# A change to a kernel

A Trainium2 kernel in raw Bass. Each change is traced through the code before it is run; then its result is given, and at the end why.

## The inputs

From the reference program:

~~~python
kernel_name = 'mk_hybrid_d1_jaxref_r8_972ff3'
~~~

The reference program's inputs, by name, type and shape:

~~~text
L0_attn_a_query: float32 [4, 512, 128]
L0_attn_a_W_qkv: float32 [384, 128]
L0_attn_a_b_qkv: float32 [384]
L0_attn_a_W_out: float32 [128, 128]
L0_attn_a_b_out: float32 [128]
L0_attn_a_weight_q: float32 [16, 3, 8]
L0_attn_a_weight_v: float32 [16, 3, 8]
L0_attn_b_Wq: float32 [128, 128]
L0_attn_b_bq: float32 [128]
L0_attn_b_Wk: float32 [128, 128]
L0_attn_b_bk: float32 [128]
L0_attn_b_Wv: float32 [128, 128]
L0_attn_b_bv: float32 [128]
L0_attn_b_Wo: float32 [128, 128]
L0_attn_b_bo: float32 [128]
L0_attn_b_Ws: float32 [16, 128]
L0_attn_b_bs: float32 [16]
L0_ffn_Wg: float32 [128, 8]
L0_ffn_W1: float32 [8, 128, 256]
L0_ffn_W2: float32 [8, 256, 128]
~~~

## The kernel

This version passes the check below. Parts that the changes do not touch are left out, as marked.

~~~python
from contextlib import ExitStack
import concourse.bass as bass
from concourse import mybir
F32 = mybir.dt.float32
F16 = mybir.dt.float16
BF16 = mybir.dt.bfloat16
ALU = mybir.AluOpType
ACT = mybir.ActivationFunctionType
AX_X = mybir.AxisListType.X
P = 128
B, L, D = 4, 512, 128
T = L // P
H, DH = 16, 8
GROUPS, HG = 4, 4
E, HID = 8, 256
HALVES = HID // P
N_GLOBAL = 64
K_TOP = L // 4
# ... lines 19 to 30 left out
UNITS = HG * T + HG + HG // 2
# ... lines 32 to 36 left out
NG = B * GROUPS
class Steps:
    def __init__(self, eng, sem):
        self.eng, self.sem, self.n = eng, sem, 0
    def link(self, ins):
        self.n += 1
        ins.then_inc(self.sem, 1)
        self.eng.wait_ge(self.sem, self.n)
# ... lines 45 to 64 left out
FIRST_ROUNDS = {(2, 4): 1, (2, 5): 1, (2, 6): 2, (3, 0): 2, (3, 1): 2, (3, 2): 2, (3, 3): 2, (3, 4): 1, (3, 5): 2, (3, 6): 1}
FIRST_SCORES = {(3, 4): range(0, 3), (3, 5): range(3, 6), (3, 6): range(6, 9), (3, 7): range(9, 12)}
# ... lines 67 to 72 stand in the diff
    for g in range(NG):
        order += [("qk", g + 2)] * (g + 2 < NG)
# ... lines 75 to 80 stand in the diff
    order += [("norm", NG - 1)] + [("tail", B - 1, k) for k in range(4)]
    uses = {}
    for u in order:
        uses[u] = len(uses)
# ... lines 85 to 90 stand in the diff
    with ctx:
        def sb(name, shape, dt=F32):
            return ctx.enter_context(nc.sbuf_tensor(name, shape, dt))
# ... lines 94 to 97 left out
        HAAR = sb("HAAR", [P, P])
        HINV = sb("HINV", [P, P])
# ... lines 100 to 116 stand in the diff
        IOTA = sb("IOTA", [P, P], BF16)
        TIE = sb("TIE", [P, E, E])
# ... lines 119 to 123 left out
        X = sb("X", [P, B * T, D])
        XNT_ALL = sb("XNT_ALL", [P, B * L])
# ... lines 126 to 132 stand in the diff
        RSTD = {n: sb(f"RSTD_{n}", [P, T]) for n in "agct"}
        XN = {n: sb(f"XN_{n}", [P, T, D]) for n in "agct"}
        XB = [sb(f"XB{n}", [P, T, D]) for n in range(2)]
        HXT = sb("HXT", [P, L])
        QS = sb("QS", [P, L])
        VS = sb("VS", [P, L])
        PR = sb("PR", [P, L])
        CS = sb("CS", [P, L])
        GM = sb("GM", [P, T])
        GL = sb("GL", [P, T, E])
        GE = sb("GE", [P, T, E])
        GP = sb("GP", [P, T, E])
        GT = sb("GT", [P, T, E, E])
        GQ = sb("GQ", [P, T, E, E])
        GR = sb("GR", [P, T, E])
# ... lines 148 to 156 left out
        VGZ = [sb(f"VGZ{n}", [P, H, SLOT]) for n in range(2)]
        OH = [sb(f"OH{n}", [P, HG, T, P], BF16) for n in range(2)]
# ... lines 159 to 167 stand in the diff
        RELU = PT[0:4]
        HID_T = [PT[4:6], PT[6:8]]
# ... lines 170 to 178 stand in the diff
        OUT_BANK = BANK[0]
# ... lines 180 to 185 stand in the diff
            g_mv g_rstd g_xn g_t g_t_s g_logit g_sub g_exp g_comb
            c_mv c_rstd c_xn c_t c_t_s c_qkv c_stored
# ... lines 188 to 197 stand in the diff
        def spread_done(g):
            return 16 * HG * (g // 2 + 1)
        def full(*use):
            return USES[use] + 1
        def free(*use):
            return USES[use]
        def seq(b):
            return slice(b * T, (b + 1) * T)
        def cols(b, t=None):
# ... lines 207 to 212 stand in the diff
            return BANK[6] if w == 0 else BANK[1]
        def sel_columns(w):
# ... lines 215 to 219 left out
        def _(sp):
            sp.dma_start(X[:, seq(0), :], x[:, seq(0), :]).then_inc(S["x0_in"], 16)
            for dst, src in ((HAAR[:, :], haar), (WQV[:, :], w_qv),
                             (CHAN[:, :], chan), (ROW[:, :], rows), (WOUT[:, :], w_out),
                             (HINV[:, :], haar_inv), (IDENT[:, :], ident), (WG[:, :], w_gate),
                             (TIE[:, :, :], tie)):
# ... lines 226 to 236 stand in the diff
                    sp.dma_start(KZ[g % 3][i][r, lo:hi], KALL[g % 2][r, lo:hi]).then_inc(done, 16)
            for g in range(NG):
                sp.wait_ge(S["misc_free"], free("qk", g) + 1)
                sp.wait_ge(S["heads_zero"], 3)
# ... lines 241 to 249 stand in the diff
            steps = Steps(pool, S["pool_step"])
            link = steps.link
            def rstd(n, b):
                pool.wait_ge(S[n + "_mv"], b + 1)
                link(nc.gpsimd.tensor_scalar(VE[n][:, :], MV[n][:, :, 1], LN_EPS, None, ALU.add))
                nc.gpsimd.tensor_tensor(RSTD[n][:, :], VE[n][:, :], HALF[:, :], ALU.pow).then_inc(S[n + "_rstd"], 1)
# ... lines 256 to 274 left out
                nc.gpsimd.tensor_tensor(kst[:, :, :, DH:2 * DH], k, kst[:, :, :, 0:DH], ALU.subtract).then_inc(S["stack"], 1)
            def values(b):
# ... lines 277 to 288 left out
                pair = vgz[:, :, :].rearrange("p (m two) c -> p m two c", two=2)
                link(nc.gpsimd.tensor_copy(pair[0:64, :, 0, 2 * PART:2 * PART + DH], even))
                nc.gpsimd.tensor_copy(pair[64:128, :, 1, 2 * PART:2 * PART + DH], odd).then_inc(S["stack_v"], 1)
                pool.wait_ge(S["stack_v"], b + 1)
            def onehot(g):
                if g >= 2:
                    pool.wait_ge(S["misc_full"], full("kv", g - 2))
# ... lines 296 to 300 left out
            def attended(g):
                pool.wait_ge(S["misc_free"], free("norm", g) + 1)
                link(nc.gpsimd.tensor_tensor(SUM2[:, :, :], NRM[:, :, 0, :], NRM[:, :, 1, :], ALU.add))
                c = g % GROUPS * HG * DH
                o = AT[:, :, c:c + HG * DH].rearrange("p t (i d) -> p t i d", i=HG)
# ... lines 306 to 311 stand in the diff
            pool.wait_ge(S["x0_in"], 16)
# ... lines 313 to 320 left out
            for v32, vgz in zip(V32, VGZ):
                nc.gpsimd.memset(v32[:, :, :, DH:DH + 1], 1.0)
                pair = vgz[:, :, :].rearrange("p (m two) c -> p m two c", two=2)
# ... lines 324 to 351 left out
            for g in range(NG):
# ... lines 353 to 357 left out
                if g == SEL_GROUP:
                    attended(g - 1)
                    pool.wait_ge(S["misc_free"], free("pos") + 1)
# ... lines 361 to 364 left out
                if g % GROUPS == 0 and 2 <= b + 1 < B:
# ... lines 366 to 373 stand in the diff
                if s == 0:
                    act.wait_ge(S["a_haar"], a + 1)
                    nc.scalar.copy(HXT[:, :], A_BANK[0][:, :]).then_inc(S["a_haar_s"], 1)
                elif s == 1:
                    for n, dst in enumerate((QS, VS)):
                        act.wait_ge(S["a_qv"], 2 * a + n + 1)
                        src = A_BANK[1 + n][:, :].rearrange("p (t c) -> p t c", t=T)
# ... lines 381 to 383 left out
                        nc.scalar.copy(dv[:, :, c:P], src[:, :, c:P]).then_inc(S["a_qv_s"], 1)
# ... lines 385 to 393 left out
            def c_step(s, c):
                if s == 2:
                    act.wait_ge(S["c_t"], c + 1)
                    bank = C_BANK if c < B - 1 else BANK[0]
                    nc.scalar.copy(XNT_ALL[:, cols(c)], bank[:, :]).then_inc(S["c_t_s"], 1)
# ... lines 399 to 404 left out
            def tail(b, k):
                if k == 0:
                    act.wait_ge(S["misc_full"], full("tail", b, 0))
                    nc.scalar.activation(ATT[:, :], MISC[:, :], ACT.Copy, scale=1.0 / 3.0).then_inc(S["misc_free"], 1)
# ... lines 409 to 414 stand in the diff
            def ffn(f, beside):
                s = F[f]
                def hidden(n):
                    for hh in range(HALVES):
                        u = n * HALVES + hh
                        act.wait_ge(s["up"], u + 1)
                        if n >= 2:
                            act.wait_ge(s["square_act" if hh else "square"], n - 1)
                        nc.scalar.activation(RELU[u % 4][:, :], UP_BANK[hh][:, :], ACT.Relu).then_inc(s["relu"], 1)
                    if n >= 2:
                        act.wait_ge(s["down"], n - 1)
                    act.wait_ge(s["relu"], u)
                    nc.scalar.activation(HID_T[n % 2][0][:, :], RELU[(u - 1) % 4][:, :], ACT.Square).then_inc(s["square"], 1)
                    act.wait_ge(s["relu"], u + 1)
                    nc.scalar.activation(HID_T[n % 2][1][:, :], RELU[u % 4][:, :], ACT.Square).then_inc(s["square_act"], 1)
                hidden(0)
                for n in range(B * E):
                    if n + 1 < B * E:
                        hidden(n + 1)
                    beside(*divmod(n, E))
            def zero(dst):
# ... lines 436 to 441 stand in the diff
            zero(V32[0][:].rearrange("p t h c -> p (t h c)"))
# ... lines 443 to 452 left out
            def queries_qk(g):
                act.wait_ge(S["misc_full"], full("qk", g))
# ... lines 455 to 487 left out
            def probability(g, u):
# ... lines 489 to 493 left out
                lo, hi = key_range(r) if r < T else (0, T)
# ... lines 495 to 514 left out
            for g in range(NG):
                b = g // GROUPS + 1
                for u in range(UNITS):
# ... lines 518 to 534 left out
                    if u == TAIL_AT + 1:
                        for k in tail_in(g):
                            tail(g // GROUPS - 1, k)
                    if u == AGAIN_AT and g + 1 < NG:
# ... lines 539 to 550 stand in the diff
            link = steps.link
            def stats(n, b):
# ... lines 553 to 557 left out
                last.then_inc(S[n + "_mv"], 1)
            def normalize(n, b, to=None):
# ... lines 560 to 573 stand in the diff
                link(nc.vector.tensor_tensor(GP[:, :, :], GE[:, :, :], GM[:, :].unsqueeze(2).to_broadcast([P, T, E]), ALU.mult))
                mine = GP[:, :, :].unsqueeze(3).to_broadcast([P, T, E, E])
                other = GP[:, :, :].unsqueeze(2).to_broadcast([P, T, E, E])
                nc.vector.tensor_tensor(GT[:, :, :, :], other, mine, ALU.is_gt)
                link(nc.vector.tensor_tensor(GQ[:, :, :, :], other, mine, ALU.is_equal))
                link(nc.vector.tensor_tensor(GQ[:, :, :, :], GQ[:, :, :, :], TIE[:, :, :].unsqueeze(1).to_broadcast([P, T, E, E]), ALU.mult))
                link(nc.vector.tensor_tensor(GT[:, :, :, :], GT[:, :, :, :], GQ[:, :, :, :], ALU.add))
                link(nc.vector.reduce_sum(GR[:, :, :], GT[:, :, :, :], AX_X))
                link(nc.vector.scalar_tensor_tensor(out=GL[:, :, :], in0=GR[:, :, :], scalar=2.0, in1=GP[:, :, :],
                                                    op0=ALU.is_lt, op1=ALU.mult))
# ... lines 584 to 591 stand in the diff
                    q, v, pr = (z[:, :].rearrange("p (t c) -> p t c", t=T) for z in (QS, VS, PR))
# ... lines 593 to 599 left out
                elif s == 3:
                    dve.wait_ge(S["a_back"], a + 1)
                    dve.wait_ge(S["a_xb"], a + 1)
                    nc.vector.tensor_tensor(X[:, seq(a), :], A_BANK[1][:, :].rearrange("p (t d) -> p t d", t=T),
                                            XB[a % 2][:, :, :], ALU.add).then_inc(S["a_x1"], 1)
# ... lines 605 to 613 left out
            def c_step(s, c):
# ... lines 615 to 624 left out
                elif s == 3 + T:
                    dve.wait_ge(S["c_qkv"], (c + 1) * (T + 1))
                    nc.vector.tensor_tensor(VG[64:128, c, :], c_bank(c, T)[64:128, 0:D], ROW[64:128, 3 * D:4 * D],
                                            ALU.add).then_inc(S["c_stored"], 1)
            def tail(b, k):
                if k == 1:
                    dve.wait_ge(S["misc_full"], full("tail", b, 1))
                    dve.wait_ge(S["t_xb"], b + 1)
                    nc.vector.tensor_tensor(X[:, seq(b), :], MISC[:, :].rearrange("p (t d) -> p t d", t=T), XB[b % 2][:, :, :],
                                            ALU.add).then_inc(S["misc_free"], 1)
                    dve.wait_ge(S["misc_free"], free("tail", b, 1) + 1)
                    stats("t", b)
                elif k == 2:
                    normalize("t", b)
# ... lines 639 to 644 stand in the diff
                s = F[f]
                for n in range(B * E):
                    b, e = divmod(n, E)
                    before(b, e)
                    dve.wait_ge(s["down"], n + 1)
                    if e:
                        dve.wait_ge(s["acc"], n)
                    for t in range(T):
                        xt = X[:, b * T + t, :]
                        last = nc.vector.scalar_tensor_tensor(out=xt, in0=DOWN_BANK[n % 2][:, t * P:(t + 1) * P],
                                                              scalar=COMB[:, b * T + t, e:e + 1], in1=xt,
                                                              op0=ALU.mult, op1=ALU.add)
                    last.then_inc(s["acc"], 1)
                    after(b, e)
            taken = [0, 0]
            def rounds(w, halves):
                sc, sw, m8 = SC[0:ROWS_SEL, :], SW[0:ROWS_SEL, :], M8[0:ROWS_SEL, :]
                for n in range(taken[w], taken[w] + halves):
                    if n == 0:
                        dve.wait_ge(S["sel_score_s"], w + 1)
                    src = sc if n < 2 else sw
# ... lines 666 to 686 left out
            def maximum(g, w):
# ... lines 688 to 691 left out
                if t < T:
                    lo, hi = key_range(t)
# ... lines 694 to 742 left out
            def first_after(b, e):
                if b + 2 < B and e == 5:
# ... lines 745 to 750 stand in the diff
                    mask(0)
            ffn(0, first_before, first_after)
            c_step(0, B - 1)
            dve.wait_ge(S["sel_t"], 1)
            marks(BANK[1]).then_inc(S["sel_t_s"], 1)
            maxima(range(12, 14))
            dve.wait_ge(S["sel_pos"], 1)
            places(0, BANK[2]).then_inc(S["sel_done"], 1)
# ... lines 759 to 776 left out
            for g in range(NG):
                b = g // GROUPS - 1
                for u in range(UNITS):
                    maxima(scored_beside(g, u))
                    if (g, u) in MORE_ROUNDS:
# ... lines 782 to 787 stand in the diff
                    if (g, u) == (SEL_GROUP, POS_AT + 1):
                        dve.wait_ge(S["misc_full"], full("pos"))
                        places(1, MISC).then_inc(S["misc_free"], 1)
# ... lines 791 to 798 left out
                    if u == TAIL_AT + 1:
                        for k in tail_in(g):
                            if k != 2:
# ... lines 802 to 818 stand in the diff
            def transposes(dst, src):
                for t in range(T):
                    last = nc.tensor.transpose(dst[:, t * P:(t + 1) * P], src[:, t, :], IDENT[:, :])
                return last
# ... lines 823 to 876 left out
            def tail(b, k):
                pe.wait_ge(S["misc_free"], free("tail", b, k))
                if k == 0:
                    pe.wait_ge(S["att_done"], (b + 1) * GROUPS)
                    last = transposes(MISC, AT)
                elif k == 1:
                    for t in range(T):
# ... lines 884 to 893 stand in the diff
                    last = nc.tensor.transpose(dst[:, t * P:(t + 1) * P], src[:, t, c:c + HG, :].rearrange("p h c -> p (h c)"),
                                               IDH[:, :])
                return last
            def transpose_qk(g):
                pe.wait_ge(S["stack"], g // GROUPS + 1)
                pe.wait_ge(S["misc_free"], free("qk", g))
                transpose_stack(MISC16[:, 0:L], QST[g // GROUPS % 2], g)
                transpose_stack(MISC16[:, L:2 * L], KST[g // GROUPS % 2], g).then_inc(S["misc_full"], 1)
            def ffn(f, beside, next_batch):
                s = F[f]
                def up(n):
                    b, e = divmod(n, E)
                    for hh in range(HALVES):
                        u = n * HALVES + hh
                        if n:
                            pe.wait_ge(s["relu"], u - 1)
                        mm(UP_BANK[hh][:, :], W1[:, e, hh * P:(hh + 1) * P], XNT_ALL[:, cols(b)],
                           start=True, stop=True).then_inc(s["up"], 1)
# ... lines 912 to 954 left out
            def p1(g, w):
# ... lines 956 to 961 left out
                if t < T:
# ... lines 963 to 965 left out
                    lo, hi = key_range(t)
                    last = mm(bank[:, 0:(hi - lo) * P], q[:, t * P:(t + 1) * P], k[:, lo * P:hi * P], start=True, stop=True)
                else:
                    if w == HG * T + HG:
                        pe.wait_ge(TOP_KEYS_IN[g % 2], spread_done(g))
                    first, n = (KS0, K_TOP) if t == T else (KG0, N_GLOBAL)
# ... lines 972 to 974 left out
            def p2(g, r, n):
# ... lines 976 to 979 left out
                if r < T:
                    lo, hi = key_range(r)
                    first = True
                    for side, q in ((0, r - 1), (1, r + 1)):
                        if lo <= q < hi:
                            mm(bank[:, (q - lo) * P:(q - lo + 1) * P], IDB[:, :], BANDK[:, side, :],
                               start=first, stop=False, skip_group_check=True)
                            first = False
# ... lines 988 to 996 left out
            def pv(g, r):
                count = HG // 2 if r == T + 1 else HG
# ... lines 999 to 1098 left out
            for g in range(NG):
                for u in range(UNITS):
# ... lines 1101 to 1112 left out
                    if (g, u) == (SEL_GROUP, SEL_AT):
                        pe.wait_ge(S["sel_mask"], 2)
                        pe.wait_ge(S["misc_free"], free("sel"))
# ... lines 1116 to 1121 stand in the diff
                    if u == KV_AT and g + 2 < NG:
                        gather_kv(g + 2)
                    if u == TAIL_AT:
                        for k in tail_in(g):
                            tail(g // GROUPS - 1, k)
# ... lines 1127 to 1142 stand in the diff
    from concourse.bass_utils import run_bass_kernel_spmd
    a = {n: np.asarray(v) for n, v in inputs.items()}
    A, M, W = "L0_attn_a_", "L0_attn_b_", "L0_ffn_"
# ... lines 1146 to 1158 left out
    row = np.concatenate([a[A + "b_out"], a[M + "bq"], a[M + "bk"], a[M + "bv"], a[M + "bo"]])
# ... lines 1160 to 1162 left out
    for level, first in ((3, 0), (3, 16), (2, 32), (1, 64)):
# ... lines 1164 to 1197 left out
~~~

## The check

Each version is built for the chip and then run in the instruction-level simulator with its race detector on. The run must end, and the outputs must be finite and agree with the reference within bounds. A version can fail by a data race, a semaphore race, a deadlock, NaN or inf, wrong values, a read of memory that it has not written, or a refusal by the build. The simulator fills memory that was never written with NaN and refuses most reads of bytes that still belong to an earlier tile. The race detector takes semaphore waits and drains, with what follows from them, as order. Queue order serves between TensorE's matmuls and transposes, except in the row-tile case below; on another engine it does not order a compute instruction's write after an earlier compute instruction's read, whatever the distance. It also counts as data races, when nothing orders them, two engines on one PSUM bank and 32-partition quadrant, reads included; two matmuls from different row tiles of one tiling mode into one bank and quadrant; and two Pool instructions in which different Q7 cores both read or both write the same 16 partitions, the cores being counted from each operand's start partition. A wait on an engine's compute instruction covers its earlier compute instructions. Most reads of SBUF or PSUM bytes last written under another tensor's name are refused, padding included.

## Change 1, to the kernel above

~~~diff
--- before.py
+++ after.py
@@ -67,6 +67,18 @@
 ZERO_AT = {(0, 3): (1, 0), (0, 4): (1, 1), (0, 7): (1, 2), (1, 0): (1, 3), (1, 3): (2, 0), (1, 4): (2, 1), (1, 7): (2, 2),
            (2, 0): (2, 3), (2, 4): (0, 0), (2, 6): (0, 1), (2, 7): (0, 2), (3, 0): (0, 3)}
 MORE_ROUNDS = {(g, u) for g in range(5) for u in range(1, 22, 3)} - {(4, 13), (4, 16), (4, 19)}
+WAVE = 2
+JT = WAVE * T
+NT = (2 * JT * P + E * (P - 1)) // P
+REGION = JT * P
+SLOTS = E * REGION + P
+ROW_W = D + 2
+UNUSED = 4096
+IN_RING, Y_RING = 8, 4
+DENSE = (B - WAVE) * E
+TWO_TILES = 11
+ROUTE_AT, TABLE_AT = 11, 17
+SUM_AT = {14: 0, 15: 1}
 SEL_GROUP, SEL_AT, POS_AT = 5, 7, 11
 def shared_bank_uses():
     order = [("qk", 0), ("qk", 1), ("kv", 0), ("again", 0), ("kv", 1)]
@@ -75,6 +87,7 @@
         order += [("sel",)] * (g == SEL_GROUP)
         order += [("norm", g - 1)] * (g > 0)
         order += [("pos",)] * (g == SEL_GROUP)
+        order += [("route", routed(g))] * (routed(g) is not None)
         order += [("kv", g + 2)] * (g + 2 < NG)
         order += [("tail", g // GROUPS - 1, k) for k in tail_in(g)]
         order += [("again", g + 1)] * (g + 1 < NG)
@@ -85,6 +98,14 @@
     return uses
 def tail_in(g):
     return (g % GROUPS,) if g >= GROUPS else ()
+def routed(g):
+    return g // GROUPS - 2 if g % GROUPS == 0 and g // GROUPS - 2 in range(WAVE) else None
+def tile_steps(m):
+    first = 2 * min(m, TWO_TILES) + max(m - TWO_TILES, 0)
+    count = 2 if m < TWO_TILES else 1
+    return [i for i in range(first, first + count) if i < NT]
+def slot_count(slot):
+    return len(range(slot, NT, Y_RING))
 def build(nc, x, w_qv, w_out, haar, haar_inv, chan, rows, w_gate, w1, w2, w_qkv, w_s, w_o,
           ident, band_q, band_k, tri, iota, tie, kshift, out):
     ctx = ExitStack()
@@ -100,17 +121,19 @@
         CHAN = sb("CHAN", [P, 10])
         ROW = sb("ROW", [P, 5 * D])
         WG = sb("WG", [P, E])
-        W1 = sb("W1", [P, E, HID])
-        W2 = sb("W2", [P, E, HALVES, D])
+        W12 = sb("W12", [P, E + 1, HID + HALVES * D])
+        W1 = W12[:, 0:E, 0:HID]
+        W2 = W12[:, 0:E, HID:].rearrange("p e (h d) -> p e h d", h=HALVES)
         WQKV = sb("WQKV", [P, 3 * D])
         WS = sb("WS", [P, SLOT])
         WO = sb("WO", [P, D])
         IDENT = sb("IDENT", [P, P])
         BANDQ = sb("BANDQ", [P, 3 * P])
         BANDK = sb("BANDK", [P, 2, P], BF16)
-        BANDK32 = sb("BANDK32", [P, 2 * P])
-        TRI32 = sb("TRI32", [P, 2 * P])
-        IOTA32 = sb("IOTA32", [P, P])
+        POS = sb("POS", [P, T, P])
+        BANDK32, TRI32 = (POS[:, 2 * n:2 * n + 2, :].rearrange("p t s -> p (t s)") for n in range(2))
+        SUM2 = sb("SUM2", [P, T * HG, DH])
+        IOTA32 = SUM2[:, :, :].rearrange("p n d -> p (n d)")
         IDB = sb("IDB", [P, P], BF16)
         IDH = sb("IDH", [P, P], F16)
         TRI = sb("TRI", [P, 2, P], BF16)
@@ -126,7 +149,6 @@
         COMB = sb("COMB", [P, B * T, E])
         QKV = sb("QKV", [P, B * T, 3 * D])
         VG = sb("VG", [P, B, D])
-        POS = sb("POS", [P, T, P])
         STAT = {n: sb(f"STAT_{n}", [P, T, 6]) for n in "agct"}
         MV = {n: sb(f"MV_{n}", [P, T, 2]) for n in "agct"}
         VE = {n: sb(f"VE_{n}", [P, T]) for n in "agct"}
@@ -159,9 +181,9 @@
         QT1 = [sb(f"QT1{n}", [P, L], F16) for n in range(2)]
         QT2 = [sb(f"QT2{n}", [P, L], F16) for n in range(2)]
         KALL = [sb(f"KALL{n}", [P, KW], F16) for n in range(2)]
+        KZ_LATER = [[sb(f"KZ{n}{i}", [P, L]) for i in range(HG)] for n in "BC"]
         KZ = [[r[:, :].bitcast(F16) for r in (QS, VS, PR, HXT)],
-              [sb(f"KZB{i}", [P, L])[:, :].bitcast(F16) for i in range(HG)],
-              [sb(f"KZC{i}", [P, L])[:, :].bitcast(F16) for i in range(HG)]]
+              *([r[:, :].bitcast(F16) for r in later] for later in KZ_LATER)]
         VSEL = [sb(f"VSEL{n}", [P, HG, SLOT]) for n in range(3)]
         JUNK = [XN[n][:, :, :].rearrange("p t d -> p (t d)") for n in "ac"]
         PT = [sb(f"PT{n}", [P, L]) for n in range(PT_RING)]
@@ -170,9 +192,34 @@
         OS = sb("OS", [P, L])
         RD = sb("RD", [P, T * HG, 3])
         NRM = sb("NRM", [P, T * HG, 3, DH])
-        SUM2 = sb("SUM2", [P, T * HG, DH])
         AT = sb("AT", [P, T, D])
         ATT = CS
+        U32 = mybir.dt.uint32
+        MSK = sb("MSK", [P, JT, E], BF16)
+        IDX = sb("IDX", [P, 2, JT], U32)
+        IDY = sb("IDY", [P, Y_RING], U32)
+        PIDX = sb("PIDX", [P, 1])
+        EBASE = sb("EBASE", [P, E])
+        K128 = sb("K128", [P, JT])
+        TILEI = sb("TILEI", [P, NT])
+        TABLE = sb("TABLE", [P, NT], mybir.dt.int32)
+        small = XN["g"][:, :, :].rearrange("p t d -> p (t d)")
+        GW, GK, GS = (small[:, n * T * E:(n + 1) * T * E].rearrange("p (t e) -> p t e", t=T) for n in range(3))
+        NTE, FIRST, LAST, COUNT = (small[:, P + n * E:P + (n + 1) * E] for n in range(4))
+        TE, TS = (small[:, 2 * P + n * NT:2 * P + (n + 1) * NT] for n in range(2))
+        QKV_A, QKV_B = (QKV[:, n * JT:(n + 1) * JT, :].rearrange("p n c -> p (n c)") for n in range(2))
+        XROW = QKV_A[:, 0:2 * JT * ROW_W].rearrange("p (k j c) -> p k j c", k=2, j=JT)
+        QKV_A = QKV_A[:, 2 * JT * ROW_W:]
+        YST = [QKV_A[:, n * D:(n + 1) * D] for n in range(Y_RING)]
+        XTS = [QKV_A[:, (Y_RING + n) * P:(Y_RING + n + 1) * P] for n in range(2)]
+        XT_IN = [QKV_B[:, n * ROW_W:(n + 1) * ROW_W] for n in range(IN_RING)]
+        QKV_B = QKV_B[:, IN_RING * ROW_W:]
+        TR = [QKV_B[:, n * HID:(n + 1) * HID] for n in range(2)]
+        TH = [QKV_B[:, (2 + n) * HID:(3 + n) * HID] for n in range(2)]
+        WST = [*KZ_LATER[0], *KZ_LATER[1]]
+        YB = [[r[:, :].rearrange("p (t d) -> p t d", t=T) for r in pair] for pair in ((QS, VS), (PR, HXT))]
+        XS = nc.dram_tensor("xs", [SLOTS, ROW_W], F32)
+        YT = nc.dram_tensor("yt", [2 * JT * P, D], F32)
         BANK = [ctx.enter_context(nc.psum_tensor(f"BANK{n}", [P, 512], F32)) for n in range(8)]
         UP_BANK, DOWN_BANK = BANK[0:2], BANK[2:4]
         A_BANK, C_BANK = BANK[4:7], BANK[7]
@@ -180,6 +227,7 @@
         P2_BANK = BANK[1:4]
         P1_BANK = BANK[4:7]
         MISC = BANK[7]
+        T_BANK, U_BANK, D_BANK = BANK[4], BANK[5:7], BANK[3]
         MISC16 = MISC[:, :].bitcast(F16)
         names = """x0_in x_in first_in rest_in bias_ready consts_ready
             a_mv a_rstd a_xn a_haar a_haar_s a_qv a_qv_s a_prod a_coef a_coef_s a_back a_xb a_x1
@@ -188,10 +236,16 @@
             sel_score sel_score_s sel_mask sel_t sel_t_s sel_pos sel_done
             zero_ready act_zero1 act_zero2 heads_zero keys_in0 keys_in1 top_keys_in0 top_keys_in1 stack stack_hi value_hi stack_v onehot onehot_dve p1_done max_done
             misc_full misc_free p2_done exp_done pv_done out_s att_done
+            g_twice r_mask r_idx r_table zeroed scattered
+            tile_in0 tile_in1 tile_in2 tile_in3 tile_in4 tile_in5 tile_in6 tile_in7 tile_t tile_xt tile_up tile_relu tile_sq tile_down tile_y
+            y_out0 y_out1 y_out2 y_out3 y_in0 y_in1 x_sum
             t_xb t_mv t_rstd t_xn t_exp t_comb stored dve_step pool_step""".split()
         S = {n: sem(n) for n in names}
         F = [{n: sem(f"ffn{f}_{n}") for n in ("up", "relu", "square", "square_act", "down", "acc")}
              for f in range(2)]
+        TILE_IN = [S[f"tile_in{n}"] for n in range(IN_RING)]
+        Y_OUT = [S[f"y_out{n}"] for n in range(Y_RING)]
+        Y_IN = [S["y_in0"], S["y_in1"]]
         KEYS_IN = [S["keys_in0"], S["keys_in1"]]
         TOP_KEYS_IN = [S["top_keys_in0"], S["top_keys_in1"]]
         USES = shared_bank_uses()
@@ -207,6 +261,8 @@
             return slice(b * L, (b + 1) * L) if t is None else slice(b * L + t * P, b * L + (t + 1) * P)
         def c_bank(c, t):
             return C_BANK if c < B - 1 else BANK[3 if t % 2 == 0 else 0]
+        def t_norm(b, t):
+            return XROW[:, 0, b * T + t, 0:D] if b < WAVE else XN["t"][:, t, :]
         def c_norm(c):
             return XN["c"] if c < B - 1 else XN["t"]
         def score_bank(w):
@@ -226,11 +282,15 @@
                 sp.dma_start(dst, src).then_inc(S["first_in"], 16)
             for b in range(1, B):
                 sp.dma_start(X[:, seq(b), :], x[:, seq(b), :]).then_inc(S["x_in"], 16)
-            for dst, src in ((W1[:, :, :], w1), (W2[:, :, :, :], w2), (WQKV[:, :], w_qkv),
+            for dst, src in ((W1, w1), (W2, w2), (WQKV[:, :], w_qkv),
                              (BANDK32[:, :], band_k), (TRI32[:, :], tri), (IOTA32[:, :], iota),
                              (WS[:, :], w_s), (WO[:, :], w_o), (BANDQ[:, :], band_q),
                              (KSH[:, :], kshift)):
                 sp.dma_start(dst, src).then_inc(S["rest_in"], 16)
+            sp.wait_ge(S["act_zero1"], 1)
+            per, reps = SLOTS * ROW_W // P, 25
+            sp.dma_start(XS[:, :].rearrange("r c -> (r c)").rearrange("(p k n) -> p k n", p=P, k=reps),
+                         W12[:, E, 0:per // reps].unsqueeze(1).to_broadcast([P, reps, per // reps])).then_inc(S["zeroed"], 16)
             def spread(g, lo, hi, done):
                 for i in range(HG):
                     r = slice(32 * i, 32 * i + 32)
@@ -241,9 +301,38 @@
                 spread(g, 0, KS0, KEYS_IN[g % 2])
                 sp.wait_ge(S["misc_free"], free("kv", g) + 1)
                 spread(g, KS0, KW, TOP_KEYS_IN[g % 2])
-            for b in range(B):
-                sp.wait_ge(F[1]["acc"], b * E + E)
+            sp.wait_ge(S["r_table"], 1)
+            sp.wait_ge(S["scattered"], 16 * 2 * JT)
+            sp.wait_ge(S["stack"], B)
+            sp.wait_ge(S["stack_v"], B)
+            sp.wait_ge(S["p2_done"], (NG - 2) * UNITS)
+            for n in range(NT):
+                slot = n % IN_RING
+                row = sp.value_load(TABLE[0:1, n:n + 1], min_val=0, max_val=E * JT)
+                if n == HG:
+                    sp.wait_ge(S["p2_done"], (NG - 1) * UNITS)
+                if n >= IN_RING:
+                    sp.wait_ge(S["tile_y"], n - IN_RING + 1)
+                sp.dma_start(XT_IN[slot], XS[:, :].rearrange("(r p) c -> p r c", p=P)[:, bass.DynSlice(row, 1), :]
+                             .rearrange("p r c -> p (r c)")).then_inc(TILE_IN[slot], 16)
+                sp.dma_start(WST[slot][:, :], W12[:, bass.DynSlice(row // JT, 1), :].rearrange("p e c -> p (e c)")
+                             ).then_inc(TILE_IN[slot], 16)
+            def store(b):
                 sp.dma_start(out[:, seq(b), :], X[:, seq(b), :]).then_inc(S["stored"], 16)
+            sp.wait_ge(F[1]["acc"], E)
+            store(WAVE)
+            sp.wait_ge(S["p2_done"], NG * UNITS)
+            for slot in range(Y_RING):
+                sp.wait_ge(Y_OUT[slot], 16 * slot_count(slot))
+            for b in range(WAVE):
+                for k in range(2):
+                    first = k * JT * P + b * L
+                    sp.dma_start(YB[b][k], YT[first:first + L, :].rearrange("(t p) d -> p t d", p=P)).then_inc(Y_IN[b], 16)
+            for b in range(WAVE):
+                sp.wait_ge(S["x_sum"], b + 1)
+                store(b)
+            sp.wait_ge(F[1]["acc"], DENSE)
+            store(B - 1)
             sp.wait_ge(S["stored"], 16 * B)
         @block.gpsimd
         def _(pool):
@@ -306,6 +395,21 @@
                 two = SUM2[:, :, :].rearrange("p (t i) d -> p t i d", t=T)
                 third = NRM[:, :, 2, :].rearrange("p (t i) d -> p t i d", t=T)
                 nc.gpsimd.tensor_tensor(o, two, third, ALU.add).then_inc(S["att_done"], 1)
+            def scatter(b, n):
+                j, k = b * T + n // 2, n % 2
+                if n == 0:
+                    pool.wait_ge(S["zeroed"], 16)
+                    pool.wait_ge(S["r_idx"], b + 1)
+                    pool.wait_ge(S["g_twice"], b + 1)
+                nc.gpsimd.indirect_dma_start(
+                    XS[:, :], bass.IndirectOffsetOnAxis(ap=IDX[:, k, j:j + 1], axis=0), XROW[:, k, j, :], None,
+                    bounds_check=SLOTS - 1, oob_is_err=False).then_inc(S["scattered"], 16)
+            def tile_out(n):
+                slot = n % Y_RING
+                pool.wait_ge(S["tile_y"], n + 1)
+                nc.gpsimd.indirect_dma_start(
+                    YT[:, :], bass.IndirectOffsetOnAxis(ap=IDY[:, slot:slot + 1], axis=0), YST[slot], None,
+                    bounds_check=2 * JT * P - 1, oob_is_err=False).then_inc(Y_OUT[slot], 16)
             nc.gpsimd.memset(ZERO[:, :], 0.0).then_inc(S["zero_ready"], 1)
             link(nc.gpsimd.memset(HALF[:, :], -0.5))
             rstd("a", 0)
@@ -366,8 +470,16 @@
                     stacks(b + 1)
                 if g % GROUPS == 1 and 2 <= b + 1 < B:
                     values(b + 1)
+                for a in range(WAVE):
+                    lo = T * (g - GROUPS * a - 2 * GROUPS - 2 + a)
+                    if 0 <= lo < 2 * T:
+                        for n in range(lo, lo + T):
+                            scatter(a, n)
             attended(NG - 1)
-            rstd("t", B - 1)
+            for n in range(NT):
+                tile_out(n)
+                if n == 5:
+                    rstd("t", B - 1)
         @block.scalar
         def _(act):
             def a_step(s, a):
@@ -409,6 +521,9 @@
                 elif k == 2:
                     act.wait_ge(S["misc_full"], full("tail", b, 2))
                     nc.scalar.copy(XNT_ALL[:, cols(b)], MISC[:, :]).then_inc(S["misc_free"], 1)
+                    if b < WAVE:
+                        j = slice(b * T, (b + 1) * T)
+                        nc.scalar.copy(XROW[:, 1, j, 0:D], XROW[:, 0, j, 0:D]).then_inc(S["g_twice"], 1)
             def t_exp(b):
                 act.wait_ge(S["misc_free"], free("tail", b, 3) + 1)
                 nc.scalar.activation(GE[:, :, :], GL[:, :, :], ACT.Exp).then_inc(S["t_exp"], 1)
@@ -436,6 +551,7 @@
                 n = dst.shape[1]
                 return nc.scalar.copy(dst, ZERO[:, 0:1].to_broadcast([P, n]))
             act.wait_ge(S["zero_ready"], 1)
+            zero(W12[:, E, :])
             for st in (*QST, *KST):
                 last = zero(st[:].rearrange("p t h c -> p (t h c)").bitcast(F32))
             last.then_inc(S["act_zero1"], 1)
@@ -539,12 +655,48 @@
                         transposed_again(g + 1)
             outputs(NG - 1)
             t_exp(B - 2)
-            def last_beside(b, e):
-                if b == 0 and e in (1, 4):
-                    tail(B - 1, 0 if e == 1 else 2)
-                if b == 0 and e == 5:
+            def tile_copy(n):
+                act.wait_ge(S["tile_t"], n + 1)
+                nc.scalar.copy(XTS[n % 2], T_BANK[:, 0:P]).then_inc(S["tile_xt"], 1)
+            def tile_hidden(n):
+                act.wait_ge(S["tile_up"], n + 1)
+                nc.scalar.activation(TR[n % 2], U_BANK[n % 2][:, 0:HID], ACT.Relu).then_inc(S["tile_relu"], 1)
+                if n >= 2:
+                    act.wait_ge(S["tile_down"], n - 1)
+                act.wait_ge(S["tile_relu"], n + 1)
+                nc.scalar.activation(TH[n % 2], TR[n % 2], ACT.Square).then_inc(S["tile_sq"], 1)
+            def tile_step(i):
+                if i + 1 < NT:
+                    tile_copy(i + 1)
+                tile_hidden(i)
+            s = F[1]
+            def hidden(n):
+                for hh in range(HALVES):
+                    u = n * HALVES + hh
+                    act.wait_ge(s["up"], u + 1)
+                    if n >= 2:
+                        act.wait_ge(s["square_act" if hh else "square"], n - 1)
+                    nc.scalar.activation(RELU[u % 4][:, :], UP_BANK[hh][:, :], ACT.Relu).then_inc(s["relu"], 1)
+                if n >= 2:
+                    act.wait_ge(s["down"], n - 1)
+                act.wait_ge(s["relu"], u)
+                nc.scalar.activation(HID_T[n % 2][0][:, :], RELU[(u - 1) % 4][:, :], ACT.Square).then_inc(s["square"], 1)
+                act.wait_ge(s["relu"], u + 1)
+                nc.scalar.activation(HID_T[n % 2][1][:, :], RELU[u % 4][:, :], ACT.Square).then_inc(s["square_act"], 1)
+            tile_copy(0)
+            hidden(0)
+            for m in range(DENSE):
+                steps = tile_steps(m)
+                for i in steps[0:1]:
+                    tile_step(i)
+                if m + 1 < DENSE:
+                    hidden(m + 1)
+                if m in (1, 4):
+                    tail(B - 1, 0 if m == 1 else 2)
+                if m == 5:
                     t_exp(B - 1)
-            ffn(1, last_beside)
+                for i in steps[1:]:
+                    tile_step(i)
         @block.vector
         def _(dve):
             steps = Steps(dve, S["dve_step"])
@@ -560,14 +712,15 @@
                 dve.wait_ge(S[n + "_rstd"], b + 1)
                 to = to or XN[n]
                 for t in range(T):
-                    last = nc.vector.tensor_scalar(to[:, t, :], X[:, b * T + t, :], MV[n][:, t, 0:1],
+                    dst = t_norm(b, t) if n == "t" else to[:, t, :]
+                    last = nc.vector.tensor_scalar(dst, X[:, b * T + t, :], MV[n][:, t, 0:1],
                                                    RSTD[n][:, t:t + 1], ALU.subtract, ALU.mult)
                 last.then_inc(S[n + "_xn"], 1)
             def gate_differences(logits, done):
                 link(nc.vector.reduce_max(GM[:, :], logits, AX_X))
                 nc.vector.tensor_tensor(GL[:, :, :], logits, GM[:, :].unsqueeze(2).to_broadcast([P, T, E]),
                                         ALU.subtract).then_inc(done, 1)
-            def gate(n, b):
+            def ranks(n, b):
                 dve.wait_ge(S[n + "_exp"], b + 1)
                 link(nc.vector.reduce_sum(GM[:, :], GE[:, :, :], AX_X))
                 link(nc.vector.reciprocal(GM[:, :], GM[:, :]))
@@ -584,8 +737,79 @@
                 link(nc.vector.reduce_sum(GM[:, :], GL[:, :, :], AX_X))
                 link(nc.vector.tensor_scalar(GM[:, :], GM[:, :], 1e-8, None, ALU.add))
                 link(nc.vector.reciprocal(GM[:, :], GM[:, :]))
-                nc.vector.tensor_tensor(COMB[:, seq(b), :], GL[:, :, :], GM[:, :].unsqueeze(2).to_broadcast([P, T, E]),
-                                        ALU.mult).then_inc(S[n + "_comb"], 1)
+            def weights(dst):
+                return nc.vector.tensor_tensor(dst, GL[:, :, :], GM[:, :].unsqueeze(2).to_broadcast([P, T, E]), ALU.mult)
+            def gate(n, b):
+                ranks(n, b)
+                weights(COMB[:, seq(b), :]).then_inc(S[n + "_comb"], 1)
+            def choices(b):
+                j = slice(b * T, (b + 1) * T)
+                ranks("t", b)
+                nc.vector.tensor_scalar(MSK[:, j, :], GR[:, :, :], 2.0, None, ALU.is_lt).then_inc(S["r_mask"], 1)
+                link(weights(GW))
+                for k in range(2):
+                    link(nc.vector.scalar_tensor_tensor(out=GK, in0=GR[:, :, :], scalar=float(k), in1=GW,
+                                                        op0=ALU.is_equal, op1=ALU.mult))
+                    link(nc.vector.reduce_sum(XROW[:, k, j, D], GK, AX_X))
+            def slots(b):
+                j = slice(b * T, (b + 1) * T)
+                dve.wait_ge(S["misc_full"], full("route", b))
+                if b == WAVE - 1:
+                    link(nc.vector.tensor_copy(COUNT, MISC[:, T * E:T * E + E]))
+                nc.vector.tensor_tensor(GS, MISC[:, 0:T * E].rearrange("p (t e) -> p t e", t=T),
+                                        EBASE[:, :].unsqueeze(1).to_broadcast([P, T, E]), ALU.add).then_inc(S["misc_free"], 1)
+                dve.wait_ge(S["misc_free"], free("route", b) + 1)
+                for k in range(2):
+                    link(nc.vector.scalar_tensor_tensor(out=GK, in0=GR[:, :, :], scalar=float(k), in1=GS,
+                                                        op0=ALU.is_equal, op1=ALU.mult))
+                    with nc.allow_low_precision(reason="row numbers, whole and below 2 ** 24"):
+                        last = nc.vector.reduce_sum(IDX[:, k, j], GK, AX_X)
+                    if k == 0:
+                        link(last)
+                last.then_inc(S["r_idx"], 1)
+            def table():
+                many = GT[:, :, :, :].rearrange("p t e f -> p (t e f)")[:, 0:E * JT].rearrange("p (e k) -> p e k", e=E)
+                begun = GQ[:, :, :, :].rearrange("p t e f -> p (t e f)")[:, 0:NT * E].rearrange("p (n e) -> p n e", e=E)
+                link(nc.vector.tensor_tensor(many, COUNT.unsqueeze(2).to_broadcast([P, E, JT]),
+                                             K128[:, :].unsqueeze(1).to_broadcast([P, E, JT]), ALU.is_gt))
+                link(nc.vector.reduce_sum(NTE, many, AX_X))
+                link(nc.vector.tensor_tensor(many, TIE[:, :, :], NTE.unsqueeze(1).to_broadcast([P, E, E]), ALU.mult))
+                link(nc.vector.reduce_sum(FIRST, many, AX_X))
+                link(nc.vector.tensor_tensor(LAST, FIRST, NTE, ALU.add))
+                link(nc.vector.tensor_tensor(begun, TILEI[:, :].unsqueeze(2).to_broadcast([P, NT, E]),
+                                             LAST.unsqueeze(1).to_broadcast([P, NT, E]), ALU.is_ge))
+                link(nc.vector.reduce_sum(TE, begun, AX_X))
+                link(nc.vector.tensor_tensor(begun, begun, NTE.unsqueeze(1).to_broadcast([P, NT, E]), ALU.mult))
+                link(nc.vector.reduce_sum(TS, begun, AX_X))
+                link(nc.vector.tensor_tensor(TS, TILEI[:, :], TS, ALU.subtract))
+                link(nc.vector.scalar_tensor_tensor(out=TS, in0=TE, scalar=float(JT), in1=TS, op0=ALU.mult, op1=ALU.add))
+                nc.vector.tensor_scalar(TABLE[:, :], TS, float(E * JT), None, ALU.min).then_inc(S["r_table"], 1)
+            def routing_constants():
+                dve.wait_ge(S["rest_in"], 160)
+                scratch = GT[:, :, :, :].rearrange("p t e f -> p (t e f)")[:, 0:P]
+                nc.vector.tensor_scalar(EBASE[:, :], IOTA32[:, 0:E], float(REGION), -float(REGION + 1), ALU.mult, ALU.add)
+                nc.vector.tensor_scalar(K128[:, :], IOTA32[:, 0:JT], float(P), -float(P), ALU.mult, ALU.add)
+                nc.vector.tensor_scalar(TILEI[:, :], IOTA32[:, 0:NT], -1.0, None, ALU.add)
+                link(nc.vector.tensor_tensor(scratch, IDENT[:, :], IOTA32[:, :], ALU.mult))
+                link(nc.vector.reduce_sum(PIDX[:, :], scratch, AX_X))
+                link(nc.vector.tensor_scalar(PIDX[:, :], PIDX[:, :], -float(P + 1 + UNUSED), None, ALU.add))
+            def row_numbers():
+                dve.wait_ge(S["stack"], WAVE)
+                dve.wait_ge(S["stack_v"], WAVE)
+                link(nc.vector.tensor_scalar(XROW[:, :, :, D + 1], IOTA[:, 0:2 * JT].rearrange("p (k j) -> p k j", k=2),
+                                             float(P), PIDX[:, 0:1], ALU.mult, ALU.add))
+            def tile_y(n):
+                slot, row = n % Y_RING, XT_IN[n % IN_RING]
+                dve.wait_ge(S["tile_down"], n + 1)
+                if n >= Y_RING:
+                    dve.wait_ge(Y_OUT[slot], 16 * (n // Y_RING))
+                nc.vector.tensor_scalar(IDY[:, slot:slot + 1], row[:, D + 1:D + 2], float(UNUSED), None, ALU.add)
+                nc.vector.tensor_scalar(YST[slot], D_BANK[:, 0:D], row[:, D:D + 1], None, ALU.mult).then_inc(S["tile_y"], 1)
+            def add_experts(b):
+                dve.wait_ge(Y_IN[b], 32)
+                x = X[:, seq(b), :]
+                link(nc.vector.tensor_tensor(x, x, YB[b][0], ALU.add))
+                nc.vector.tensor_tensor(x, x, YB[b][1], ALU.add).then_inc(S["x_sum"], 1)
             def a_step(s, a):
                 if s == 1:
                     dve.wait_ge(S["a_qv_s"], 2 * a + 2)
@@ -639,6 +863,8 @@
                 elif k == 3:
                     dve.wait_ge(S["misc_full"], full("tail", b, 3))
                     gate_differences(MISC[:, 0:T * E].rearrange("p (t e) -> p t e", t=T), S["misc_free"])
+                elif k == 4 and b < WAVE:
+                    choices(b)
                 elif k == 4:
                     gate("t", b)
             def ffn(f, before, after):
@@ -745,6 +971,8 @@
                     stats("a", b + 2)
                 if b + 2 < B and e == 6:
                     normalize("a", b + 2)
+                if (b, e) == (0, 5):
+                    routing_constants()
                 rounds(0, 2 * FIRST_ROUNDS.get((b, e), 0))
                 maxima(FIRST_SCORES.get((b, e), ()))
                 if (b, e) == (B - 1, E - 2):
@@ -782,6 +1010,12 @@
                         rounds(1, 1)
                         if taken[1] == 2 * ROUNDS:
                             mask(1)
+                    if (g, u) == (SEL_GROUP, 2):
+                        row_numbers()
+                    if routed(g) is not None and u == ROUTE_AT + 1:
+                        slots(routed(g))
+                    if routed(g) == WAVE - 1 and u == TABLE_AT:
+                        table()
                     if (g, u) == (SEL_GROUP, SEL_AT + 1):
                         dve.wait_ge(S["misc_full"], full("sel"))
                         marks(MISC).then_inc(S["misc_free"], 1)
@@ -802,17 +1036,31 @@
                                 tail(b, k)
             tail(B - 2, 4)
             divide(NG - 1)
-            def last_before(b, e):
-                if b == 0 and e == 0:
-                    dve.wait_ge(S["t_comb"], B - 1)
-                if b == B - 1 and e == 0:
-                    dve.wait_ge(S["t_comb"], B)
-            def last_after(b, e):
-                if b == 0:
-                    k = {2: 1, 3: 2, 5: 3, 6: 4}.get(e)
-                    if k:
-                        tail(B - 1, k)
-            ffn(1, last_before, last_after)
+            s = F[1]
+            dve.wait_ge(S["t_comb"], 1)
+            for m in range(DENSE):
+                b, e = WAVE + m // E, m % E
+                steps = tile_steps(m)
+                for i in steps[0:1]:
+                    tile_y(i)
+                if m == E:
+                    dve.wait_ge(S["t_comb"], 2)
+                dve.wait_ge(s["down"], m + 1)
+                if e:
+                    dve.wait_ge(s["acc"], m)
+                for t in range(T):
+                    xt = X[:, b * T + t, :]
+                    last = nc.vector.scalar_tensor_tensor(out=xt, in0=DOWN_BANK[0][:, t * P:(t + 1) * P],
+                                                          scalar=COMB[:, b * T + t, e:e + 1], in1=xt,
+                                                          op0=ALU.mult, op1=ALU.add)
+                last.then_inc(s["acc"], 1)
+                for i in steps[1:]:
+                    tile_y(i)
+                k = {2: 1, 3: 2, 5: 3, 6: 4}.get(m)
+                if k:
+                    tail(B - 1, k)
+                if m in SUM_AT:
+                    add_experts(SUM_AT[m])
         @block.tensor
         def _(pe):
             mm = nc.tensor.matmul
@@ -884,10 +1132,50 @@
                         last = mm(MISC[:, t * P:(t + 1) * P], ATT[:, t * P:(t + 1) * P], WO[:, :], start=True, stop=True)
                 elif k == 2:
                     pe.wait_ge(S["t_xn"], b + 1)
-                    last = transposes(MISC, XN["t"])
+                    for t in range(T):
+                        last = nc.tensor.transpose(MISC[:, t * P:(t + 1) * P], t_norm(b, t), IDENT[:, :])
                 else:
                     last = gating(MISC, b)
                 last.then_inc(S["misc_full"], 1)
+            def route(b):
+                j0 = b * T
+                pe.wait_ge(S["r_mask"], b + 1)
+                pe.wait_ge(S["misc_free"], free("route", b))
+                for t in range(T):
+                    for j in range(j0 + t, -1, -1):
+                        last = mm(MISC[:, t * E:(t + 1) * E], TRI[:, 0 if j == j0 + t else 1, :], MSK[:, j, :],
+                                  start=(j == j0 + t), stop=(j == 0))
+                if b == WAVE - 1:
+                    for j in range(JT):
+                        last = mm(MISC[:, T * E:T * E + E], TRI[:, 1, :], MSK[:, j, :], start=(j == 0), stop=(j == JT - 1))
+                last.then_inc(S["misc_full"], 1)
+            def tile_turn(n):
+                pe.wait_ge(TILE_IN[n % IN_RING], 32 * (n // IN_RING + 1))
+                if n:
+                    pe.wait_ge(S["tile_xt"], n)
+                nc.tensor.transpose(T_BANK[:, 0:P], XT_IN[n % IN_RING][:, 0:D], IDENT[:, :]).then_inc(S["tile_t"], 1)
+            def tile_up(n):
+                pe.wait_ge(S["tile_xt"], n + 1)
+                if n >= 2:
+                    pe.wait_ge(S["tile_relu"], n - 1)
+                for hh in range(HALVES):
+                    last = mm(U_BANK[n % 2][:, hh * P:(hh + 1) * P], WST[n % IN_RING][:, hh * P:(hh + 1) * P], XTS[n % 2],
+                              start=True, stop=True)
+                last.then_inc(S["tile_up"], 1)
+            def tile_down(n):
+                pe.wait_ge(S["tile_sq"], n + 1)
+                if n:
+                    pe.wait_ge(S["tile_y"], n)
+                for hh in range(HALVES):
+                    last = mm(D_BANK[:, 0:D], TH[n % 2][:, hh * P:(hh + 1) * P],
+                              WST[n % IN_RING][:, HID + hh * D:HID + (hh + 1) * D], start=(hh == 0), stop=(hh == HALVES - 1))
+                last.then_inc(S["tile_down"], 1)
+            def tile_step(i):
+                if i + 1 < NT:
+                    tile_up(i + 1)
+                if i + 2 < NT:
+                    tile_turn(i + 2)
+                tile_down(i)
             def transpose_stack(dst, src, g):
                 c = g % GROUPS * HG
                 for t in range(T):
@@ -1116,6 +1404,8 @@
                         sel_marks(MISC).then_inc(S["misc_full"], 1)
                     if u == NORM_AT and g:
                         norm(g - 1)
+                    if routed(g) is not None and u == ROUTE_AT:
+                        route(routed(g))
                     if (g, u) == (SEL_GROUP, POS_AT):
                         pe.wait_ge(S["misc_free"], free("pos"))
                         sel_places(MISC).then_inc(S["misc_full"], 1)
@@ -1127,16 +1417,42 @@
                     if u == AGAIN_AT and g + 1 < NG:
                         transpose_again(g + 1)
             pv(NG - 1, T + 1)
+            tile_turn(0)
+            tile_up(0)
             norm(NG - 1)
-            def last_beside(b, e):
-                if b == 0:
-                    k = {1: 0, 2: 1, 4: 2, 5: 3}.get(e)
-                    if k is not None:
-                        tail(B - 1, k)
-            def tail_done(b):
-                if b == B - 1:
+            s = F[1]
+            def up(m):
+                b, e = WAVE + m // E, m % E
+                for hh in range(HALVES):
+                    u = m * HALVES + hh
+                    if m:
+                        pe.wait_ge(s["relu"], u - 1)
+                    mm(UP_BANK[hh][:, :], W1[:, e, hh * P:(hh + 1) * P], XNT_ALL[:, cols(b)],
+                       start=True, stop=True).then_inc(s["up"], 1)
+            up(0)
+            tile_turn(1)
+            for m in range(DENSE):
+                e = m % E
+                steps = tile_steps(m)
+                if m + 1 == E:
                     pe.wait_ge(S["misc_free"], free("tail", B - 1, 3) + 1)
-            ffn(1, last_beside, tail_done)
+                if m + 1 < DENSE:
+                    up(m + 1)
+                for i in steps[0:1]:
+                    tile_step(i)
+                pe.wait_ge(s["square"], m + 1)
+                pe.wait_ge(s["square_act"], m + 1)
+                pe.wait_ge(s["acc"], m)
+                for t in range(T):
+                    for hh in range(HALVES):
+                        last = mm(DOWN_BANK[0][:, t * P:(t + 1) * P], HID_T[m % 2][hh][:, t * P:(t + 1) * P],
+                                  W2[:, e, hh, :], start=(hh == 0), stop=(hh == HALVES - 1))
+                last.then_inc(s["down"], 1)
+                k = {1: 0, 2: 1, 4: 2, 5: 3}.get(m)
+                if k is not None:
+                    tail(B - 1, k)
+                for i in steps[1:]:
+                    tile_step(i)
 def kernel(**inputs):
     import numpy as np
     import concourse.bacc as bacc
~~~

### Trace

1. Hunks in order.
 - Constants: JT=8, NT=(2048+1016)//128=23, REGION=1024, SLOTS=8320, DENSE=16.
 - Bank-use order gains "route". `tile_steps` is added.
 - W1 and W2 become views of W12. BANDK32 and TRI32 view POS, and IOTA32 views SUM2.
 - KZ_LATER is named. Routing buffers are added; XROW, YST, XTS, XT_IN, TR and TH lie inside QKV, and WST is KZ_LATER. XS and YT are in DRAM.
 - Banks get the names T=4, U=5,6 and D=3. Semaphores are added.
 - SP: a zeroing DMA, tile loads, then stores. Pool: `scatter` and `tile_out`. ACT: the copy to XROW half 1, the zeroed W12 row, and a final loop of tiles and dense experts.
 - DVE: `choices`, `slots`, `table`, `tile_y`, `add_experts` and the final loop. PE: `route`, `tile_turn`/`tile_up`/`tile_down` and the final loop.

2. Shapes. `per` = 8320*130/128 = 8450 = 25*338, and 338 fits the 512-wide W12 row. QKV_A needs 16*130=2080 plus 4*128 plus 2*128, so 2848 of 3072. QKV_B needs 8*130=1040 plus 1024, so 2064 of 3072. `small` ends at 256+46=302 of 512. `begun` takes 184 of 256. All fit.

3. Row numbers. With iota from 1, EBASE = 1024(e+1)-1025 = 1024e-1, so an inclusive rank r lands at 1024e+r-1. The row number is 128*i+p-4096; `tile_y` adds 4096. A zeroed row gives 4096, above the bound 2047, and is dropped. TABLE clamps at 64: XS block 64 covers rows 8192..8319, and 64//8=8 is the zero row of W12, which is `zero(W12[:, E, :])` ahead of `act_zero1`. The contents of TRI are set outside the printed lines.

4. Does SP overwrite a KZ buffer still being read? Slots 0..3 are KZB, last used by group 13; the wait `(NG - 2) * UNITS` covers groups 0..13. Slots 4..7 are KZC, last used by group 14; at n=4 the wait is `(NG - 1) * UNITS`. Closed.

5. Does XROW overwrite live QKV of batches 0 and 1? `row_numbers` at (5,2) waits for stack 2 and stack_v 2, and the DVE normalisation of tail(0,2) comes later on the same engine behind that wait. Readers in the omitted lines are not visible.

6. Scatter counts: lo = 4(g-10-3a), so a=0 runs at g=10,11 and a=1 at g=13,14. That is 16 DMAs and the SP wait is 256, the full total. `r_idx` and `g_twice` are both waited for. The Trainium skill's DMA page says only the full count proves the data landed, and the full count is what is used here.

7. Tile rings. TILE_IN gets 32 per turn, and a refill waits for `tile_y` n-7. PE waits 32*(n//8+1). Y_OUT is waited for at 16*(n//4) before YST and IDY are reused. D_BANK waits for `tile_y` n, T_BANK for `tile_xt` n, and U_BANK for `tile_relu` n-1. No opening.

8. Start of the final loop. PE: tile_turn(0), then tile_up(0), which needs tile_xt 1. ACT reaches tile_copy(0) after outputs(15) and t_exp(2); t_exp(2) needs misc_free from tail(2,3), freed by DVE in group 15. None of these needs norm(15), which PE issues after tile_up(0). It proceeds.

9. Trip m=0. PE: up(1), tile_up(1), tile_turn(2), tile_down(0), down(0), then tile_step(1). ACT: tile_copy(1), tile_hidden(0), hidden(1), then tile_step(1). DVE: tile_y(0), accumulate, tile_y(1). Every wait points at something already issuable. Dense DOWN_BANK[0] is guarded by `pe.wait_ge(S["acc"]...)`, written as `pe.wait_ge(s["acc"], m)`.

10. The tail of batch 3 is threaded through these trips.
 - m=1: PE issues tail 0 before its second tile, and ACT's tail 0 also precedes its second tile. It advances.
 - m=2: DVE does tail 1 after tile_y(5). Pool's rstd comes after tile_out(5), which needs tile_y 6; that is already counted.
 - m=3: DVE normalises after tile_y(7), which needs Y_OUT[3] at 16, from tile_out(3). It advances.
 - m=4: PE tail 2 needs t_xn 4 from DVE m=3; ACT's copy follows. It advances.

11. Trip m=5, `tile_steps(5)` = [10, 11]. Does the exp wait meet its increment? ACT's order is tile_step(10), hidden(6), `t_exp(B - 1)`, then tile_step(11). `t_exp` waits `free("tail", b, 3) + 1` on misc_free. tail(3,3) is the last use in the order, so that value needs its own increment, which is DVE's `gate_differences(..., S["misc_free"])` in tail k=3.

12. DVE's order at m=5 is tile_y(10), the accumulate for m=5, `for i in steps[1:]: tile_y(i)` = tile_y(11), and only then `k = {2: 1, 3: 2, 5: 3, 6: 4}.get(m)` giving tail(3,3). tile_y(11) waits for `tile_down` >= 12.

13. The twelfth `tile_down` increment is PE's tile_down(11), inside PE's tile_step(11). It waits for `tile_sq` >= 12. That comes from ACT's tile_hidden(11), and ACT runs tile_hidden(11) only in tile_step(11), after t_exp. Might ACT's tile_step(10) have supplied it? It runs tile_copy(11) and tile_hidden(10), so tile_sq stops at 11. PE is in fact held earlier still: tile_up(12) waits for tile_xt 13, from tile_copy(12), which is also in ACT's tile_step(11).

14. The ring is closed: ACT t_exp(3) waits for DVE tail(3,3); DVE sits at tile_y(11) waiting for PE tile_down(11); PE waits for ACT tile_step(11), queued behind t_exp. The waits execute in each engine's own program order, so no timing avoids it. The old loop had no tile between DVE's accumulate and its tail, so no such ring existed.

15. Remaining places. SUM_AT at 14 and 15 comes after all tiles, and SP reaches the YB loads after acc 8 and every Y_OUT. t_comb counts 1 and 2 fit, as `choices` does not raise it. The table arithmetic is linked step by step.

16. Ranking: the cycle at m=5 is met on every schedule. No printed line shows a race or a refused operand before it; omitted readers of QKV and POS leave a small doubt. The forecast is a hang among ACT, DVE and PE at tile 11.

Verdict before the run: it deadlocks (chance of passing: 3 in 100).

### Result

The version deadlocked.

~~~text
DeadlockException: Deadlock detected!
simulate(): machine quiescent with 8 timeline(s) still parked — deadlock:
  Core 0: DVE waits for PE, PE waits for ACT, ACT waits for DVE.
  Core 0: DVE is stuck at I-5675 (EventSemaphore, just before kernel.py:806): tile_down (Sem184) is 11 and must be >= 12. PE I-10691 (Matmult, kernel.py:1170) would add 1, but comes 7 instructions after I-10682, where PE is stuck; 11 more instructions would add to it.
  Core 0: PE is stuck at I-10682 (EventSemaphore, just before kernel.py:1162): tile_xt (Sem180) is 12 and must be >= 13. ACT I-3295 (TensorCopy, kernel.py:660) would add 1, but comes 1 instruction after I-3293, where ACT is stuck; 10 more instructions would add to it.
  Core 0: ACT is stuck at I-3293 (Activation, kernel.py:529): misc_free (Sem159) is 83 and must be >= 84. DVE I-5681 (TensorTensor, kernel.py:721) would add 1, but comes 4 instructions after I-5675, where DVE is stuck.
  Core 0: SP is stuck at I-11024 (FusedRegOps, just before kernel.py:316): tile_y (Sem185) is 11 and must be >= 12. DVE I-5677 (TensorScalarPtr, kernel.py:807) would add 1, but comes 2 instructions after I-5675, where DVE is stuck; 11 more instructions would add to it.
  Core 0: PL is stuck at I-1412 (RegisterMove, just before kernel.py:410): tile_y (Sem185) is 11 and must be >= 12. DVE I-5677 (TensorScalarPtr, kernel.py:807) would add 1, but comes 2 instructions after I-5675, where DVE is stuck; 11 more instructions would add to it.
~~~

## Trying a fix

Steps 11 to 14 found this ring. ACT at `t_exp(B - 1)` needs `misc_free` 84, DVE at `tile_y(11)` needs `tile_down` 12, and PE at `tile_up(12)` needs `tile_xt` 13. ACT must run `tile_step(11)` before that exp, matching DVE's order. The other tail handoffs do not close one.

~~~diff
--- before.py
+++ after.py
@@ -694,8 +694,8 @@
                 if m in (1, 4):
                     tail(B - 1, 0 if m == 1 else 2)
+                for i in steps[1:]:
+                    tile_step(i)
                 if m == 5:
                     t_exp(B - 1)
-                for i in steps[1:]:
-                    tile_step(i)
         @block.vector
         def _(dve):
~~~

ACT now supplies `tile_xt` 13 and `tile_sq` 12 before it waits. PE reaches `tile_down(11)`, DVE passes `tile_y(11)` and raises `misc_free` to 84. The exp still precedes ACT's trip 6, and DVE reads `GE` only at m=6, behind `t_exp`. No count changes. The remaining risk is a fault in later tiles, the final sums or left-out readers that the deadlock hid; the printed ring waits look complete. Chance of passing: 84 in 100.

The patched version passed the check.

The run confirms that the reordering removes the ring; it does not cover a chip, on which the patched version was not run. The patch cures the fault and adds no wait. It gives up placing the exp ahead of ACT's tile 11. "ACT must run `tile_step(11)` before that exp" is too strong: DVE could instead run tail(3, 3) before `tile_y(11)`, since PE issues its tail(3, 3) before its own `tile_step(11)`.

## Why change 1 failed

The deciding rule comes from the code and the message: each engine meets its waits in its own program order, so a closed ring of waits holds on every schedule. Before the change ACT reached this exp after `hidden(6)`, and what DVE's tail needed from ACT stood ahead of the exp in ACT's order; part of PE's old loop is left out, but the kernel before the change passed. A chip would hang too: the Trainium skill's page on debugging hangs lists an unsatisfiable set of semaphore waits as a cause. Not run on a chip.

The trace in hindsight. The forecast was right. Steps 11 to 14 decided it, and they hold. Step 9 quotes "`pe.wait_ge(S["acc"]...)`", but S has no such name; the code has `pe.wait_ge(s["acc"], m)`, which the same sentence then gives. The trace named no second fault, and the run showed none. Steps 3 and 5 left the contents of TRI and unseen readers of QKV open, and step 16 readers of POS; the passing run of the patched version, which differs from the failing one only in this reordering, speaks for them in the simulator.

To carry over. When new work is interleaved with existing cross-engine handshakes, write out each engine's order for every trip that holds a handshake, and check that no engine waits for the handshake before work that the engine giving it waits for first, directly or through a third engine.
